# A change to a kernel

A Trainium2 kernel in raw Bass. Each change is traced through the code before it is run; then its result is given, and at the end why.

## The inputs

From the reference program:

~~~python
kernel_name = 'mk_decoder_preln_d2_seqx_r8_8fcdd1'
~~~

The reference program's inputs, by name, type and shape:

~~~text
x: float32 [2, 256, 512]
ctx_4096: float32 [2, 512, 512]
L0_xattn_x1_scale: float32 [1]
L0_xattn_x1_zp: float32 [1]
L0_xattn_x2_scale: float32 [1]
L0_xattn_x2_zp: float32 [1]
L0_ffn_w_gate: float32 [1376, 512]
L0_ffn_w_up: float32 [1376, 512]
L0_ffn_w_down: float32 [512, 1376]
L1_attn_freqs_cos: float32 [1, 64]
L1_attn_freqs_sin: float32 [1, 64]
L1_attn_wq: float32 [4096, 512]
L1_attn_wk: float32 [1024, 512]
L1_attn_wv: float32 [1024, 512]
L1_attn_wo: float32 [512, 4096]
L1_attn_k_cache: float32 [128, 32, 8, 128]
L1_attn_v_cache: float32 [128, 32, 8, 128]
L1_attn_block_idx: int32 [16]
L1_xattn_Wq: float32 [1536, 512]
L1_xattn_Wk: float32 [384, 512]
L1_xattn_Wv: float32 [384, 512]
L1_xattn_Wo: float32 [512, 1536]
L1_ffn_gate_w: float32 [512, 8]
L1_ffn_expert_w: float32 [8, 512, 512]
~~~

## The kernel

This version passes the check below. Parts that the changes do not touch are left out, as marked.

~~~python
from contextlib import ExitStack
import numpy as np
import concourse.bass as bass
from concourse import mybir
F32, BF16, U32, I32 = mybir.dt.float32, mybir.dt.bfloat16, mybir.dt.uint32, mybir.dt.int32
U16 = mybir.dt.uint16
F8, FR = mybir.dt.float8e4, mybir.dt.float32r
ALU, ACT, AX = mybir.AluOpType, mybir.ActivationFunctionType, mybir.AxisListType
P = 128
B, S, D = 2, 256, 512
TOK = B * S
RT = TOK // P
KT = D // P
CTX = 512
TOPK = int(np.log(D))
LAGS = TOPK - 1
HALF = D // 2 + 1
MX = 32
INTER = 1376
IT = -(-INTER // P)
IP = IT * P
ROUND = 1.5 * 2.0 ** 23
EXPONENT = 0x7F800000
EXPONENT16 = 0x7F80
TINY = 2.0 ** -100
HD1, NH1, KV1 = 128, 32, 8
BLK, NSEL = 32, 16
HD2, NH2, KV2 = 96, 16, 4
GH = 4
KEYS = 768
KK = KEYS // P
NEXP = 8
UNITS = GH * RT
PK = GH * HD2 // P
PIECE = HD2 // PK
Q_UNITS = {5: (0, 0, KT), 8: (1, 0, KT), 11: (2, 0, KT), 14: (3, 0, KT // 2), 15: (3, KT // 2, KT)}
V_UNITS = {6: (0, 0, 3), 7: (0, 3, 6), 9: (1, 0, 3), 10: (1, 3, 6), 12: (2, 0, 3), 13: (2, 3, 6)}
NEW_V_UNITS = {0: 2, 1: 3}
Q_UNITS2 = {2: (2, 0, KT // 2), 3: (2, KT // 2, KT), 9: (0, 0, KT), 12: (1, 0, KT)}
V_UNITS2 = {7: (0, 0, 3), 8: (0, 3, 6), 10: (1, 0, 3), 11: (1, 3, 6), 13: (2, 0, 3), 14: (2, 3, 6)}
WO_UNITS2 = {4: (0,), 5: (1, 2), 6: (3,)}
Q_OUT2 = {10: 0, 13: 1}
Q_HI2 = {11: 0, 14: 1}
Q_SPLIT2 = {12: 0, 15: 1}
V_OUT2 = {9: 0, 12: 1, 15: 2}
Q_OUT = {6: 0, 9: 1, 12: 2}
Q_HI = {7: 0, 10: 1, 13: 2}
Q_SPLIT = {8: 0, 11: 1, 14: 2}
V_OUT = {8: 0, 11: 1, 14: 2}
# ... lines 50 to 55 stand in the diff
    es = ExitStack()
    with es:
        def sb(name, shape, dt=F32):
            return es.enter_context(nc.sbuf_tensor(name, shape, dt))
        def sem(name):
            return es.enter_context(nc.semaphore(name))
        X = sb("X", [P, RT, D])
        h_base = nc.sbuf_base
        H = sb("H", [P, RT, D])
        ht_base = nc.sbuf_base
        HT = sb("HT", [P, KT, TOK])
        base2 = nc.sbuf_base
        arena2 = sb("arena2", [P, B * KEYS * KV2 + B * KK * KV2 * HD2])
        identf = sb("identf", [P, P])
        identb = sb("identb", [P, P], BF16)
        onesb = sb("onesb", [P, P], BF16)
        minus_half = sb("minus_half", [P, RT])
        qconst = sb("qconst", [P, 5])
        stats = sb("stats", [P, RT, 6])
        mean_var = sb("mean_var", [P, RT, 2])
        neg_mean = sb("neg_mean", [P, RT])
        parts2 = sb("parts2", [P, RT, D // 64])
        var_eps = sb("var_eps", [P, RT])
        rstd = sb("rstd", [P, RT])
        qs = sb("qs", [P, 4])
        inv_s = sb("inv_s", [P, 2])
        s12 = sb("s12", [P, 1])
        dz = sb("dz", [P, 2])
        dzs = sb("dzs", [P, 2])
        dconst = sb("dconst", [P, 1])
        rowsum = sb("rowsum", [P, RT])
        cs = sb("cs", [P, 2])
        rope_k = sb("rope_k", [P, 2])
        rope_q = sb("rope_q", [P, 2])
        rowbase = sb("rowbase", [P, RT], I32)
        top8 = sb("top8", [P, RT, 8])
        top_at = sb("top_at", [P, RT, 8], U32)
        tapv = sb("tapv", [P, RT, TOPK])
        tapw = sb("tapw", [P, RT, TOPK])
        tapm = sb("tapm", [P, RT])
        tapoff = sb("tapoff", [P, RT, LAGS], U32)
        blkamax = sb("blkamax", [P, IP // MX])
        blkinv = sb("blkinv", [P, IP // MX])
        blkscale = sb("blkscale", [P, IP // MX])
        nmax = sb("nmax", [P, 4])
        psum_exp = sb("psum_exp", [P, 4])
        rsum = sb("rsum", [P, 4])
        gw = sb("gw", [P, KT, NEXP])
        iota8i = sb("iota8i", [P, NEXP], I32)
        iota8 = sb("iota8", [P, NEXP])
        logit = sb("logit", [P, RT, NEXP])
        gate_at = sb("gate_at", [P, RT, 2])
        gate_p = sb("gate_p", [P, 2, RT])
        gate_e = sb("gate_e", [P, RT])
        wexp = sb("wexp", [P, RT, NEXP])
        wexp2 = sb("wexp2", [P, RT, NEXP])
        bidx = sb("bidx", [1, NSEL], I32)
# ... lines 113 to 167 left out
                       HT[:].rearrange("p k t -> p (k t)")[:, IP:IP + 3 * IP // 8].bitcast(BF16))
        WQ8 = at(71680, 2 * IP, BF16).rearrange("p (i n) -> p i n", i=2)
        CTXT = at(77312, 2048).rearrange("p (k t) -> p k t", k=KT)
        CQ = at(86016, 4096, BF16).rearrange("p (b k f) -> p b k f", b=B, k=KT)
        EWK = at(94208, KT * KV2 * HD2).rearrange("p (k c) -> p k c", k=KT)
        EWV = at(100352, KT * KV2 * HD2).rearrange("p (k c) -> p k c", k=KT)
        CN = at(34048, 1024).rearrange("p (k f) -> p k f", k=2)
        HQT = at(34048, 2048, BF16).rearrange("p (k t) -> p k t", k=KT)
        CSD = at(38144, 1024).rearrange("p (b f) -> p b f", b=B)
        SG = [at(38144, IP), at(24576, IP)]
        I8 = at(43776, IP, F8)
        IQ = at(45184, IP, BF16)
        HQ = at(65536, 2048, BF16).rearrange("p (r f) -> p r f", r=RT)
        IQT = at(69632, IP, BF16).rearrange("p (k t) -> p k t", k=IT)
        H8 = at(72448, D, F8)
        HQ_COPY = at(42240, 2048, BF16).rearrange("p (r f) -> p r f", r=RT)
        WGU = at(106688, KT * 2 * IP, BF16).rearrange("p (k c) -> p k c", k=KT)
        WD = at(106688 + KT * 2 * IP * 2, IT * D, BF16).rearrange("p (k o) -> p k o", k=IT)
        WQ = at(86016, 2048).rearrange("p (j k c) -> p j k c", j=GH, k=KT)
        WO = at(94208, 2048).rearrange("p (j o) -> p j o", j=GH)
        QTH = parts_at("QTH", base + 102400, 2048).rearrange("p (j t) -> p j t", j=GH)
        OTH = parts_at("OTH", base + 110592, 2048).rearrange("p (j t) -> p j t", j=GH)
        VS1 = at(118784, KK * HD1).rearrange("p (k c) -> p k c", k=KK)
        VSL = parts_at("VSL", base + 118784, KK * HD1).rearrange("p (k c) -> p k c", k=KK)
        VSH = parts_at("VSH", base + 121856, KK * HD1).rearrange("p (k c) -> p k c", k=KK)
        VH2 = parts_at("VH2", base + 118784, B * KK * HD2).rearrange("p (i c) -> p i c", c=HD2)
        WQ2 = at(86016, PK * KT * P).rearrange("p (j k c) -> p j k c", j=PK, k=KT)
        WQL2 = parts_at("WQL2", base + 86016, PK * KT * P).rearrange("p (j k c) -> p j k c", j=PK, k=KT)
        V2_PIECES = ((0, 4), (4, 9), (9, 12))
        V2_AT = (base + 123392, base + 92160, base2 + 40960)
        VL2 = [parts_at(f"VL2_{i}", V2_AT[i], (b - a) * HD2).rearrange("p (i c) -> p i c", c=HD2)
               for i, (a, b) in enumerate(V2_PIECES)]
        VR2 = [at(123392, 4 * HD2), at(92160, 5 * HD2), at2(40960, 3 * HD2)]
        VR2 = [v.rearrange("p (i c) -> p i c", c=HD2) for v in VR2]
        def values_lo(i):
            n = [a <= i < b for a, b in V2_PIECES].index(True)
            return VL2[n][:, i - V2_PIECES[n][0], :]
        PTH = parts_at("PTH", base + 61440, 2 * KK * TOK).rearrange("p (i k t) -> p i k t", i=2, k=KK)
        PTL = parts_at("PTL", base + 24576, 2 * KK * TOK).rearrange("p (i k t) -> p i k t", i=2, k=KK)
        HTH = parts_at("HTH", base + 124928, 2048).rearrange("p (k t) -> p k t", k=KT)
        QT = at(133120, 2048).rearrange("p (j t) -> p j t", j=GH)
        KCL = parts_at("KCL", base, 4096).rearrange("p (b g t) -> p b g t", b=NSEL, g=KV1)
        KNL = parts_at("KNL", base + 16384, 2048).rearrange("p (g t) -> p g t", g=KV1)
        EKL = parts_at("EKL", base, EKSIZE, HD2).rearrange("p (h b t) -> p h b t", h=KV2, b=B)
        WQL = parts_at("WQL", base + 86016, 2048).rearrange("p (j k c) -> p j k c", j=GH, k=KT)
        WOL = parts_at("WOL", base + 94208, 2048).rearrange("p (j o) -> p j o", j=GH)
        QTL = parts_at("QTL", base + 133120, 2048).rearrange("p (j t) -> p j t", j=GH)
        HTL = parts_at("HTL", h_base, 2048).rearrange("p (k t) -> p k t", k=KT)
        OTL = parts_at("OTL", ht_base, 2048).rearrange("p (j t) -> p j t", j=GH)
        PS = es.enter_context(nc.psum_tensor("PS", [P, 8, 512], F32))
        def bank(n):
            return PS[:, n, :]
        def bankb(n):
            return PS[:, n, :].bitcast(BF16)
        SC = [PS[:, 0:2, :].rearrange("p a n -> p (a n)"), PS[:, 2:4, :].rearrange("p a n -> p (a n)")]
        B_PT, B_OT, B_MISC = (4, 5), 6, 7
# ... lines 224 to 230 stand in the diff
            vn_out0 vn_out1 vr_in v_hi v_ready pt_hi w2_in w2_hi w2_ready
            ek_in spilled kch_ready kcl_ready w_hi w_ready ht_hi ht_lo q_raw q_hi ot_hi exw_hi exw_ready
            wkv_in wk_in wo_in exw_in0 exw_in1 h2_out out_done
            consts ident rowbase_done iota_done pool_chain act_chain dve_chain
            ln_stats ln_mean ln_squared ln_var ln_rstd h_ready ht_psum ht_act ht_dve
            dft_psum sq_ready power_ready corr_psum tap_diff tap_exp off_ready tapw_ready dg_ready tap_psum tap_added
            qs_ready dzs_ready row_summed row_const h_act cn_used csum_psum csum_used q1_ready at_psum at_ready b_psum b_used
            wexp_ready wx_shifted tops_ready amax_ready step_ready magic_ready caps_ready wq_capped wq8_ready wt_psum wt_ev ectx_psum ectx_ev
            ht0_psum ht0_ready hq_ready hqt_psum hqt_ready gate_psum up_psum tanh_ready up_used sg_free iq_ready iqt_psum iqt_ready
            down_psum down_used
            ot_half ot_half_hi ot_half_ev q_moved ot_moved q_psum q_cos q_ready vn_psum vn_ev
            sc_ready nmax_ready exp_done rsum_ready pn_ready pt_psum pt_out1 pt_out0 ot_psum ot_ev
            y_psum y_added
            lg_psum lg_diff lg_exp me_psum me_added""".split()
        s = {n: sem(n) for n in names}
        wq_in = [sem(f"wq_in{j}") for j in range(GH)]
        tap_in = [sem(f"tap_in{r}") for r in range(RT)]
        h2 = nc.dram_tensor("h2", (TOK, 2 * D), F32, kind="Internal").ap()
        ek_dram = nc.dram_tensor("ek_dram", (HD2, KV2 * B, CTX), F32, kind="Internal").ap()
        ev_dram = nc.dram_tensor("ev_dram", (P, B, KK * KV2 * HD2), F32, kind="Internal").ap()
        v_dram = nc.dram_tensor("v_dram", (KEYS, KV1 * HD1), F32, kind="Internal").ap()
        h2_flat = h2.rearrange("a (b o) -> (a b) o", o=1)
        NCH = IT
        CHUNKS = [2 * D] * NCH + [IP] * (D // P)
        CONTEXT_AT = {0: (0,), 2: (1, 2), 3: (3,), 4: (4,), 5: (5,), 6: (6,), 7: (7,), 13: (8, 9)}
        CONTEXT_LATE = ((10, 11, 12), (13, 14, 15))
        TAPS_AT = {9: 0, 10: 1, 11: 2, 12: 3}
        KPAIRS = KV1 // 2
        def weight_chunk(c):
            return WX[c % 4][:, 0:CHUNKS[c]]
        def chunk_blocks(c):
            return (2, D // MX) if c < NCH else (1, IP // MX)
        def interleaved(ap, c):
            t, _ = chunk_blocks(c)
            return ap.rearrange("p (t e b) -> p t e b", t=t, e=MX)
        def tops(c):
            n, (t, _) = CHUNKS[c], chunk_blocks(c)
            half, quarter = (top_scratch[int(c >= NCH)][:, a:b] for a, b in ((0, n // 2), (n // 2, 3 * n // 4)))
            return [ap.rearrange("p (t e b) -> p t e b", t=t, e=MX >> i + 1) for i, ap in enumerate((half, quarter))]
        def of_blocks(ap, c):
            t, b = chunk_blocks(c)
            return ap[:, 0:t * b].rearrange("p (t b) -> p t b", t=t)
        def repeated(ap, c):
            t, b = chunk_blocks(c)
            return of_blocks(ap, c).unsqueeze(2).broadcast_to([P, t, MX, b])
        def weight_magic(c):
            return grid_chunks[int(c >= NCH)][:, c % 2 * IP:c % 2 * IP + CHUNKS[c]]
        def q_weights(G, j):
            if isinstance(G, int) and G in (0, KV1):
                return 2 * GH * G + j + 1
            return 2 * GH * G - GH + j + 1
        def o_weights(g, last):
            return 2 * GH * g + (2 if last else 3) * GH
        WQ_SPLIT = {0: 0, 3: 1, 6: 2, 9: 3}
        WO_SPLIT = {10: 0, 11: 1, 12: 2, 13: 3}
        def tap_diagonal(r, k):
# ... lines 287 to 289 left out
        def norm_steps(stage):
            return stage if stage < 4 else 2 * stage - 3
# ... lines 292 to 301 left out
        def _(sp):
# ... lines 303 to 470 left out
        def _(pool):
            pool.memset(identf[:], 0.0).then_inc(s["pool_chain"], 1)
# ... lines 473 to 478 left out
            for m in (identf, identb):
# ... lines 480 to 485 left out
            def layer_norm(stage, halves=range(2)):
                if stage < 3:
                    pool.wait_ge(s["ln_var"], stage + 1)
                    pool.tensor_tensor(rstd[:], var_eps[:], minus_half[:], ALU.pow).then_inc(s["ln_rstd"], 1)
                    return
                for half in halves:
                    rows = slice(2 * half, 2 * half + 2)
                    pool.wait_ge(s["ln_var"], norm_steps(stage) + half + 1)
# ... lines 494 to 567 left out
        def _(act):
# ... lines 569 to 579 left out
            def squared(stage):
                act.wait_ge(s["ln_mean"], stage + 1)
# ... lines 582 to 606 left out
            def tap_diagonals(r):
# ... lines 608 to 613 left out
                for k in range(TOPK):
                    act.activation(tap_diagonal(r, k), identf[:], ACT.Copy, scale=tapw[:, r, k:k + 1])\
# ... lines 616 to 846 left out
            for n in range(KV2):
                act.wait_ge(s["vn_psum"], 4 + n + 1)
                act.activation(EK[:, n, :, CTX:KEYS], bank(n)[0:HD2, :].rearrange("p (b t) -> p b t", b=B),
                               ACT.Copy).then_inc(s["vn_ev"], 1)
            for j in range(PK):
                act.wait_ge(s["q_psum"], KPAIRS + NH1 + j + 1)
                act.activation(QT[:, j, :], bank(4 + j), ACT.Copy, scale=float(HD2) ** -0.5)\
                   .then_inc(s["q_raw"], heads_done(KV1, j))
            def new_values_out2(r):
                act.wait_ge(s["vn_psum"], 8 + r + 1)
                act.activation(VNEW2[:, r, :], bank(V_BANKS[r])[:, 0:KV2 * HD2], ACT.Copy)\
                   .then_inc(s["vn_ev"], 1)
            def first_experts_hi():
                for e in range(2):
                    act.wait_ge(s[f"exw_in{e}"], 16)
                    act.activation(fr(EXWH[:, e]), EXW[:, e], ACT.Copy).then_inc(s["exw_hi"], 1)
            attention(KV1, KV2, False, HD2, new_values_out2, first_experts_hi)
            transposed(3)
            act.wait_ge(s["lg_diff"], 1)
            act.activation(gate_e[:], gate_e[:], ACT.Exp).then_inc(s["lg_exp"], 1)
            def expert_hi(i, e):
                act.wait_ge(s[f"exw_in{e}"], 16 * (i + 1))
                act.activation(fr(EXWH[:, e]), EXW[:, e], ACT.Copy).then_inc(s["exw_hi"], 1)
            with act.Fori(1, NEXP // 2) as i:
                for e in range(2):
                    expert_hi(i, e)
        @block.vector
        def _(dve):
            chain = [0]
            def step(ins):
                chain[0] += 1
                ins.then_inc(s["dve_chain"], 1)
                dve.wait_ge(s["dve_chain"], chain[0])
            def layer_norm(stage, first=None, second=None):
                if stage < 3:
                    def summed(out):
                        step(dve.tensor_reduce(parts2[:], parts.rearrange("p r (b e) -> p r b e", e=8),
                                               AX.X, ALU.add))
                        step(dve.tensor_reduce(out, parts2[:], AX.X, ALU.add))
                    for r in range(RT):
                        ins = dve.tensor_reduce(parts[:, r, :], X[:, r, :].rearrange("p (b e) -> p b e", e=8),
                                                AX.X, ALU.add)
                    step(ins)
                    summed(mean_var[:, :, 0])
                    dve.tensor_scalar(neg_mean[:], mean_var[:, :, 0], -1.0 / D, None, ALU.mult)\
                       .then_inc(s["ln_mean"], 1)
                    step(dve.tensor_scalar(mean_var[:, :, 0], mean_var[:, :, 0], 1.0 / D, None, ALU.mult))
                    if first:
                        first()
                    for r in range(RT):
                        dve.wait_ge(s["ln_squared"], RT * stage + r + 1)
                        ins = dve.tensor_reduce(parts[:, r, :], H[:, r, :].rearrange("p (b e) -> p b e", e=8),
                                                AX.X, ALU.add)
                    step(ins)
                    summed(var_eps[:])
                    dve.tensor_scalar(var_eps[:], var_eps[:], 1.0 / D, 1e-5, ALU.mult, ALU.add)\
                       .then_inc(s["ln_var"], 1)
# ... lines 904 to 910 stand in the diff
                        dve.wait_ge(s["ln_rstd"], norm_steps(stage) + r // 2 + 1)
                    dve.tensor_scalar(H[:, r, :], X[:, r, :], mean_var[:, r, 0:1], rstd[:, r:r + 1],
                                      ALU.subtract, ALU.mult).then_inc(s["h_ready"], 1)
            def row_stats(stage, r):
                dve.bn_stats(stats[:, r, :], X[:, r, :]).then_inc(s["ln_stats"], 1)
                if r % 2:
                    dve.wait_ge(s["ln_stats"], RT * (stage - 3) + r + 1)
                    for i in (r - 1, r):
                        ins = dve.bn_aggr(mean_var[:, i, :], stats[:, i, :])
                    step(ins)
                    dve.tensor_scalar(var_eps[:, r - 1:r + 1], mean_var[:, r - 1:r + 1, 1], 1e-5, None, ALU.add)\
                       .then_inc(s["ln_var"], 1)
            def transposed(i):
                c0 = S if i == 1 else 0
                for k in (1, 3):
                    dve.wait_ge(s["ht_psum"], KT * i + k + 1)
                    dve.tensor_copy(HT[:, k, c0:TOK], bank(k)[:, c0:TOK]).then_inc(s["ht_dve"], 1)
                if i:
                    for k in range(KT):
                        dve.wait_ge(s["ht_hi"], KT * (i - 1) + k + 1)
                        dve.tensor_tensor(fr(HTL[:, k, :]), HT[:, k, :], HTH[:, k, :], ALU.subtract)\
                           .then_inc(s["ht_lo"], 1)
            def block_scale(src, nb, down):
                step(dve.tensor_reduce(blkamax[:, 0:nb], src, AX.X, ALU.max, apply_absolute_value=True))
                a = blkamax[:, 0:nb].bitcast(U32)
                step(dve.tensor_scalar(a, a, EXPONENT, None, ALU.bitwise_and))
                step(dve.tensor_scalar(blkscale[:, 0:nb], blkamax[:, 0:nb], TINY, down, ALU.max, ALU.mult))
                step(dve.reciprocal(blkinv[:, 0:nb], blkscale[:, 0:nb]))
            def weight_exponents(c):
                dve.wait_ge(s[f"wx_in{c % 4}"], 16 * (c // 4 + 1))
                halves = weight_chunk(c).bitcast(U16).rearrange("p (n h) -> p n h", h=2)
                dve.tensor_scalar(weight_magic(c).bitcast(U16), halves[:, :, 1], EXPONENT16, None, ALU.bitwise_and)\
                   .then_inc(s["wexp_ready"], 1)
            def weight_shifted(c):
                w = weight_chunk(c)
                dve.wait_ge(s["magic_ready"], c + 1)
                dve.scalar_tensor_tensor(w, weight_magic(c), ROUND / 2, w, ALU.mult, ALU.subtract)\
                   .then_inc(s["wx_shifted"], 1)
            def weight_top(c):
                if c >= 2:
                    dve.wait_ge(s["caps_ready"], 2 * (c - 1))
                dve.wait_ge(s["tops_ready"], 2 * c + 2)
                dve.tensor_reduce(of_blocks(block_top[c % 2], c), tops(c)[1].rearrange("p t e b -> p t b e"),
                                  AX.X, ALU.max).then_inc(s["amax_ready"], 1)
            def weight_halves(c, i):
                src = tops(c)[0] if i else interleaved(weight_magic(c), c)
                n = MX >> i + 1
                if i:
                    dve.wait_ge(s["tops_ready"], 2 * c + 1)
                else:
                    dve.wait_ge(s["wexp_ready"], c + 1)
                dve.tensor_tensor(tops(c)[i], src[:, :, 0:n, :], src[:, :, n:2 * n, :], ALU.max)\
                   .then_inc(s["tops_ready"], 1)
            def weight_rounded(c):
                dve.wait_ge(s["wx_shifted"], c + 1)
                if c >= 2:
                    dve.wait_ge(s["wt_psum"], c - 1 if c - 2 < NCH else NCH + 2 * (c - 2 - NCH) + 2)
# ... lines 968 to 1134 left out
            for r in range(RT):
# ... lines 1136 to 1141 left out
                if r == RT - 1:
                    normalised(3, (0, 1))
# ... lines 1144 to 1164 left out
            def attention(first, groups, rotated, hd, first_rows, last_queries, prepare):
# ... lines 1166 to 1188 left out
                    dve.tensor_tensor(X[:, r, :], X[:, r, :], bank(bk), ALU.add).then_inc(s["y_added"], 1)
                    if r == RT - 1:
                        dve.wait_ge(s["y_added"], RT * (G + 1))
                def group(g, tail, last):
                    for u in range(UNITS):
                        U = UNITS * g + u
                        if first and tail:
                            for r in WO_UNITS2.get(u - 1, ()):
                                output_added(g - 1, r, Y_BANKS2[r])
                        if tail and u == (2 if first else 1):
                            head_out(g - 1, GH - 1)
                        if tail and u == (5 if first else 3):
                            queries_lo(g, tiles - 1)
                        if u in q_split and not last:
                            queries_lo(g + 1, q_split[u])
                        scored = not (last and u >= UNITS - 2)
                        if scored:
                            row_max(U + 2, (u + 2) % 4, u % 2)
                        cols = slice(u % 4 * P, (u % 4 + 1) * P)
                        for half in range(2):
                            ks = slice(3 * half, 3 * half + 3)
                            dve.wait_ge(s["pt_hi"], 2 * U + half + 1)
                            dve.tensor_tensor(fr(PTL[:, (u // 4) % 2, ks, cols]),
                                              bank(B_PT[half])[:, 0:3 * P].rearrange("p (k c) -> p k c", k=3),
                                              PTH[:, (u // 4) % 2, ks, cols], ALU.subtract)\
                               .then_inc(s[f"pt_out{half}"], 1)
                        if scored:
                            row_sum(U + 2, (u + 2) % 4)
                        head = (g, GH - 1) if tail and u == 0 else (g + 1, Q_OUT[u]) if u in Q_OUT and not last else None
                        if first_rows and not tail and BEGUN + u < len(FIRST_TILES):
                            first_rows(BEGUN + u)
                        if rotated and head:
                            queries_out(*head)
                        if u in v_out:
                            head_out(g, v_out[u])
                        if tail and not first and 2 <= u < 2 + RT:
                            output_added(g - 1, u - 2, Y_BANKS[u - 2])
                row_max(UNITS * first, 0, 0)
                row_max(UNITS * first + 1, 1, 1)
                row_sum(UNITS * first, 0)
                row_sum(UNITS * first + 1, 1)
                if last_queries:
                    last_queries()
                group(first, False, False)
                with dve.Fori(first + 1, first + groups - 1) as g:
                    group(g, True, False)
                group(first + groups - 1, True, True)
                if first:
                    prepare()
                n = 2 if first else 1
                for half, (hi, ev, count) in enumerate((("ot_half_hi", "ot_half_ev", n),
                                                        ("ot_hi", "ot_ev", GH * (first + groups)))):
                    cols = slice(half * S, (half + 1) * S)
                    dve.wait_ge(s[hi], count)
                    dve.tensor_tensor(fr(OTL[0:hd, GH - 1, cols]), bank(LAST_OT[half])[0:hd, cols],
                                      OTH[0:hd, GH - 1, cols], ALU.subtract).then_inc(s[ev], 1)
                for r in range(RT):
# ... lines 1246 to 1251 stand in the diff
                kind, n = FIRST_TILES[p]
                if kind == "k":
                    dst, hi, lo = (k[:, 2 * n:2 * n + 2, :].rearrange("p g t -> p (g t)") for k in (KN, KNH, KNL))
                else:
                    dst, hi, lo = (q[:, n, :] for q in (QT, QTH, QTL))
                if p == 0:
                    dve.wait_ge(s["spilled"], 32)
                rotate(p, FIRST_BANKS[p], dst, rope_k if kind == "k" else rope_q)
                split_rows(p, lo, dst, hi)
            for p in range(BEGUN):
                first_rows(p)
            def context_keys_lo():
                for h in range(KV2):
                    dve.wait_ge(s["kch_ready"], 4 + h + 1)
                    dve.tensor_tensor(fr(EKL[:, h, :, 0:CTX]), EK[:, h, :, 0:CTX], EKH[:, h, :, 0:CTX], ALU.subtract)\
                       .then_inc(s["kcl_ready"], 1)
            attention(0, KV1, True, HD1, first_rows, None, None)
            layer_norm(4)
            transposed(2)
            context_keys_lo()
            for h in range(KV2):
                dve.wait_ge(s["vn_ev"], 4 + h + 1)
                raw, hi, lo = (k[:, h, :, CTX:KEYS] for k in (EK, EKH, EKL))
                step(dve.tensor_copy(fr(hi), raw))
                dve.tensor_tensor(fr(lo), raw, hi, ALU.subtract).then_inc(s["kcl_ready"], 1)
            def first_queries(j):
                split_rows(KPAIRS + NH1 + j, QTL[:, j, :], QT[:, j, :], QTH[:, j, :], heads_done(KV1, j))
            for j in range(PK - 1):
                first_queries(j)
            def expert_lo(n, e):
                dve.wait_ge(s["exw_hi"], n + 1)
                dve.tensor_tensor(fr(EXWL[:, e]), EXW[:, e], EXWH[:, e], ALU.subtract).then_inc(s["exw_ready"], 1)
            def first_experts_lo():
                expert_lo(0, 0)
                expert_lo(1, 1)
            attention(KV1, KV2, False, HD2, None, lambda: first_queries(PK - 1), first_experts_lo)
            layer_norm(5)
            transposed(3)
            dve.wait_ge(s["lg_psum"], 1)
            step(dve.tensor_copy(logit[:], bank(4)[:, 0:RT * NEXP].rearrange("p (r e) -> p r e", r=RT)))
            for r in range(RT):
                ins = dve.max(top8[:, r, :], logit[:, r, :])
            step(ins)
            for r in range(RT):
                ins = dve.max_index(top_at[:, r, :], top8[:, r, :], logit[:, r, :])
            step(ins)
            dve.tensor_copy(gate_at[:], top_at[:, :, 0:2])
            dve.tensor_tensor(gate_e[:], top8[:, :, 1], top8[:, :, 0], ALU.subtract).then_inc(s["lg_diff"], 1)
            dve.wait_ge(s["lg_exp"], 1)
            step(dve.tensor_scalar(gate_p[:, 0, :], gate_e[:], 1.0, None, ALU.add))
            step(dve.reciprocal(gate_p[:, 0, :], gate_p[:, 0, :]))
            step(dve.tensor_tensor(gate_p[:, 1, :], gate_e[:], gate_p[:, 0, :], ALU.mult))
            for r in range(RT):
                dve.tensor_scalar(wexp[:, r, :], iota8[:], gate_at[:, r, 0:1], gate_p[:, 0, r:r + 1],
                                  ALU.is_equal, ALU.mult)
                ins = dve.tensor_scalar(wexp2[:, r, :], iota8[:], gate_at[:, r, 1:2], gate_p[:, 1, r:r + 1],
                                        ALU.is_equal, ALU.mult)
            step(ins)
            step(dve.tensor_tensor(wexp[:], wexp[:], wexp2[:], ALU.add))
            def two_experts(i, last):
                for e in range(2):
                    for r in range(RT):
                        dve.wait_ge(s["me_psum"], RT * (2 * i + e) + r + 1)
                        dve.scalar_tensor_tensor(X[:, r, :], bank(4 * e + r), wexp[:, r, bass.ds(2 * i + e, 1)],
                                                 X[:, r, :], ALU.mult, ALU.add).then_inc(s["me_added"], 1)
                    dve.wait_ge(s["me_added"], RT * (2 * i + e + 1))
                    if not last:
                        expert_lo(2 * i + e + 2, e)
            two_experts(0, False)
            with dve.Fori(1, NEXP // 2 - 1) as i:
                two_experts(i, False)
            two_experts(NEXP // 2 - 1, True)
        @block.tensor
        def _(pe):
            def transposed(i, rows=range(RT)):
                for r in rows:
                    pe.wait_ge(s["h_ready"], RT * (i and i + 2) + r + 1)
                    for k in range(KT):
                        mm = pe.transpose(bank(k)[:, r * P:(r + 1) * P], H[:, r, k * P:(k + 1) * P], identf[:])
                        if r == RT - 1:
# ... lines 1332 to 1337 stand in the diff
            def context_step(n):
                b, m = divmod(n, 8)
                pe.wait_ge(s["ctxt_in"], 16 * (b + 1))
                if n >= 2:
                    pe.wait_ge(s["ectx_ev"], n - 1)
                for k in range(KT):
                    if m < 4:
                        mm = pe.matmul(bank(6 + n % 2)[0:HD2, :], EWK[:, k, m * HD2:(m + 1) * HD2], CTXT[:, k, :],
                                       start=k == 0, stop=k == KT - 1)
                    else:
                        mm = pe.matmul(bank(6 + n % 2)[:, 0:KV2 * HD2], CTXT[:, k, (m - 4) * P:(m - 3) * P],
                                       EWV[:, k, :], start=k == 0, stop=k == KT - 1)
                mm.then_inc(s["ectx_psum"], 1)
            steps = [0]
            def weight_step(c):
                pe.wait_ge(s["wq8_ready"], c + 1)
                parts = [(0, 8)] if c < NCH else [(0, 8), (8, IT)]
                for k0, k1 in parts:
                    w = steps[0]
                    if w >= 2:
                        pe.wait_ge(s["wt_ev"], w - 1)
                    bb = bankb(4 + w % 2)
                    for n in range(k0, k1):
                        col = (n % KT) * 2 + n // KT if c < NCH else n - k0
                        mm = pe.transpose(bb[:, col * P:(col + 1) * P], WQ8[:, c % 2, n * P:(n + 1) * P], identb[:])
                    mm.then_inc(s["wt_psum"], 1)
                    steps[0] += 1
            pe.wait_ge(s["ident"], 2)
            transposed(0)
            ht_ready(0)
            pe.wait_ge(s["dft_in"], 48)
            for m in range(KT):
                for k in range(KT):
                    mm = pe.matmul(bank(m), dft_sb[:, k, m, :], HT[:, k, :], start=k == 0, stop=k == KT - 1)
                mm.then_inc(s["dft_psum"], 1)
            weight_step(0)
            pe.wait_ge(s["ew_in"], 32)
            for n in CONTEXT_AT[0]:
                context_step(n)
            weight_step(1)
            pe.wait_ge(s["power_ready"], 2)
            for r in range(RT):
                o, rows = bank(r)[:, 0:HALF], slice(r * P, (r + 1) * P)
                pe.matmul(o, SQ[:, 0, rows], idft_sb[:, 0, :], start=True, stop=False)
                pe.matmul(o, SQ[:, 1, rows], idft_sb[:, 1, :], start=False, stop=False)
                pe.matmul(o, SQ[0:1, 2, rows], nyq_sb[0:1, :], start=False, stop=True).then_inc(s["corr_psum"], 1)
            def taps(r):
                pe.wait_ge(s["dg_ready"], TOPK * (r + 1))
                pe.wait_ge(tap_in[r], 16 * LAGS)
                for k in range(TOPK):
                    src = H[:, r, :] if k == LAGS else G[r][:, k, :]
                    mm = pe.matmul(bank(r), tap_diagonal(r, k), src, start=k == 0, stop=k == LAGS)
                mm.then_inc(s["tap_psum"], 1)
            for c in range(2, len(CHUNKS)):
                weight_step(c)
                if c in TAPS_AT:
                    taps(TAPS_AT[c])
# ... lines 1395 to 1457 left out
            def down(r):
                if r:
                    pe.wait_ge(s["down_used"], r)
                pe.matmul(bank(7), identf[:], X[:, r, :], start=True, stop=False)
# ... lines 1462 to 1520 left out
            def attention(first, groups, hd, keys, new_values, first_product=None):
# ... lines 1522 to 1605 left out
                def group(g, tail, last):
                    for u in range(UNITS):
# ... lines 1608 to 1620 left out
                        for half in range(2):
# ... lines 1622 to 1624 left out
                            for k in range(3):
                                c = 3 * half + k
                                mm = pe.transpose(bank(B_PT[half])[:, k * P:(k + 1) * P],
                                                  PR[:, u % 4, c * P:(c + 1) * P], identf[:])
# ... lines 1629 to 1657 left out
                                pe.wait_ge(s["y_added"], RT * g)
                            head_values(g, *V_UNITS[u])
                scores(first, UNITS * first, 0, 0)
                scores(first, UNITS * first + 1, 1, 1)
                v_steps = 8 if first else 0
                for n in range(2 if first else 0):
                    pe.wait_ge(s["q_ready"], KPAIRS + GH * first + n + 1)
                    new_values(n, V_BANKS[n])
                if first_product:
                    first_product(BEGUN)
                group(first, False, False)
                with pe.Fori(first + 1, first + groups - 1) as g:
                    group(g, True, False)
                g = first + groups - 1
                group(g, True, True)
                pe.wait_ge(s["exp_done"], UNITS * (g + 1))
                pe.wait_ge(s["y_added"], RT * g)
                for r in range(RT):
                    project_out(g, r, LAST_BANKS[r], range(GH - 1), last=True)
                last_head_values(g)
                pe.wait_ge(s["ot_half_ev"], 2 if first else 1)
                for r in range(RT):
                    if r == RT // 2:
                        pe.wait_ge(s["ot_ev"], GH * (g + 1))
                    project_out(g, r, LAST_BANKS[r], range(GH - 1, GH), last=True)
            def first_product(p):
                kind, n = FIRST_TILES[p]
                if p < 2:
                    pe.wait_ge(s["vn_ev"], 3 + p)
                elif p == 3:
                    pe.wait_ge(s["down_used"], RT)
                elif p > 3:
                    pe.wait_ge(s["q_raw"], p - 1)
                if kind == "k":
                    new_keys1(n, FIRST_BANKS[p])
                else:
                    project_q(n, 0, FIRST_BANKS[p], HD1)
            transposed(1, (2, 3))
            first_product(0)
            ht_ready(1)
            pe.wait_ge(s["ht_lo"], KT)
            for p in range(1, BEGUN):
                first_product(p)
            def new_values2(r, bk):
                for k in range(KT):
                    rows = slice(r * P, (r + 1) * P)
                    mm = product(bank(bk)[:, 0:KV2 * HD2], HTH[:, k, rows], HTL[:, k, rows], WV2H[:, k, :],
                                 WV2L[:, k, :], k == 0, k == KT - 1)
                mm.then_inc(s["vn_psum"], 1)
            pe.wait_ge(s["q_ready"], 2)
            pe.wait_ge(s["kcl_ready"], 4)
            def keys1(g, b, part):
                gs = bass.ds(g, 1)
                if part == 0:
                    return [k[:, :, gs, :].rearrange("p b a t -> p b (a t)") for k in (KCH, KCL)]
                return [k[:, gs, :].rearrange("p a t -> p (a t)") for k in (KNH, KNL)]
            def keys2(g, b, part):
# ... lines 1715 to 1720 stand in the diff
            for n in range(KV2):
                for k in range(KT):
                    if n == 0:
                        pe.wait_ge(s["ht_lo"], KT + k + 1)
                    heads = slice(n * HD2, (n + 1) * HD2)
                    mm = product(bank(n)[0:HD2, :], WK2H[:, k, heads], WK2L[:, k, heads], HTH[:, k, :], HTL[:, k, :],
                                 k == 0, k == KT - 1)
                mm.then_inc(s["vn_psum"], 1)
            for j in range(PK):
                project_q(j, KV1, 4 + j, HD2)
            pe.wait_ge(s["vn_ev"], 8)
            pe.wait_ge(s["kcl_ready"], 12)
# ... lines 1733 to 1738 stand in the diff
            for r in range(RT):
                for k in range(KT):
                    mm = pe.matmul(bank(4)[:, r * NEXP:(r + 1) * NEXP], HT[:, k, r * P:(r + 1) * P], gw[:, k, :],
                                   start=k == 0, stop=k == KT - 1)
            mm.then_inc(s["lg_psum"], 1)
            pe.wait_ge(s["ht_lo"], 3 * KT)
            def two_experts(i, banks_used):
                for e in range(2):
                    pe.wait_ge(s["exw_ready"], 2 * i + e + 1)
                    if e == 1 and not banks_used:
                        pe.wait_ge(s["lg_diff"], 1)
                    for r in range(RT):
                        if banks_used:
                            pe.wait_ge(s["me_added"], RT * (2 * i - 2 + e) + r + 1)
                        for k in range(KT):
                            rows = slice(r * P, (r + 1) * P)
                            mm = product(bank(4 * e + r), HTH[:, k, rows], HTL[:, k, rows], EXWH[:, e, k, :],
                                         EXWL[:, e, k, :], k == 0, k == KT - 1)
                        mm.then_inc(s["me_psum"], 1)
            two_experts(0, False)
            with pe.Fori(1, NEXP // 2) as i:
                two_experts(i, True)
def tables():
    n = np.arange(D)
    f = np.arange(D // 2)
    fwd = np.empty((D, D))
    fwd[:, :D // 2] = np.cos(2 * np.pi * np.outer(n, f) / D)
    fwd[:, D // 2:] = np.sin(2 * np.pi * np.outer(n, f) / D)
    fwd[:, D // 2] = np.cos(np.pi * n)
    lag = np.arange(HALF)
    inv = np.cos(2 * np.pi * np.outer(f, lag) / D) * np.where(f == 0, 1, 2)[:, None] / D
    nyq = (np.cos(np.pi * lag) - 1)[None, :] / D
    fwd = fwd.reshape(KT, P, KT, P).transpose(1, 0, 2, 3)
    inv = inv.reshape(2, P, HALF).transpose(1, 0, 2)
    return fwd.astype(np.float32), inv.astype(np.float32), nyq.astype(np.float32)
def kernel(**inputs):
    import numpy as _np
    import concourse.bacc as _bacc
    from concourse import mybir as _mybir
    from concourse.bass_utils import run_bass_kernel_spmd as _run
    a = {k: _np.asarray(v) for k, v in inputs.items()}
    def tiled(w):
        return w.reshape(-1, P, w.shape[1]).transpose(1, 0, 2)
    def halves(w):
        return _np.concatenate([w[..., 0::2], w[..., 1::2]], -1)
    def per_head(w, hd):
        w = w.reshape(-1, GH, hd, KT, P).transpose(0, 1, 4, 3, 2)
        return w
    def packed(w, axis):
        heads = _np.split(w, GH, axis)
        pieces = _np.split(heads[GH - 1], PK, axis)
        return _np.concatenate([t for j in range(PK) for t in (heads[j], pieces[j])], axis)
    def interleaved(w, axis):
        w = _np.moveaxis(w, axis, 0)
        w = w.reshape(-1, MX, *w.shape[1:]).swapaxes(0, 1).reshape(w.shape)
        return _np.moveaxis(w, 0, axis)
    def padded(w, rows, cols):
# ... lines 1796 to 1835 left out
~~~

## The check

Each version is built for the chip and then run in the instruction-level simulator with its race detector on. The run must end, and the outputs must be finite and agree with the reference within bounds. A version can fail by a data race, a semaphore race, a deadlock, NaN or inf, wrong values, a read of memory that it has not written, or a refusal by the build. The simulator fills memory that was never written with NaN and refuses most reads of bytes that still belong to an earlier tile.

## Change 1, to the kernel above

~~~diff
--- before.py
+++ after.py
@@ -50,6 +50,7 @@
 FIRST_TILES = (("k", 0), ("q", 0), ("q", 1), ("k", 1), ("q", 2), ("q", 3), ("k", 2), ("k", 3))
 FIRST_BANKS = (4, 5, 6, 7, 6, 7, 6, 7)
 BEGUN = 3
+KEPT = 13
 Q_AT = tuple(FIRST_TILES.index(("q", j)) for j in range(GH))
 def decoder_kernel(nc, x, ctx, ctx_t, qscale, wgu, wd, dft, idft, nyq, freqs, wq1, wk1, wv1, wo1,
                    kcache, vcache, block_idx, wq2, wk2, wv2, wo2, gate_w, expert_w, out):
@@ -224,7 +225,7 @@
         Y_BANKS = (7, 6, 7, 6)
         Y_BANKS2 = (6, 7, 6, 7)
         V_BANKS = (4, 5, 6, 7)
-        LAST_BANKS = (7, 0, 1, 2)
+        LAST_BANKS = (0, 1, 2, 7)
         LAST_OT = (B_OT, 3)
         names = """x_in qs_in dft_in freqs_in gw_in bidx_in ctxn_in ctxt_in ew_in wx_in0 wx_in1 wx_in2 wx_in3 kc_in vc_in
             wq_rounded cn_scaled cn_clipped
@@ -904,7 +905,7 @@
                     if second:
                         second()
                     dve.wait_ge(s["ln_rstd"], stage + 1)
-                normalised(stage, range(2 if stage == 2 else RT))
+                normalised(stage, range(2 if stage >= 4 else 0, 2 if stage == 2 else RT))
             def normalised(stage, rows):
                 for r in rows:
                     if stage >= 3 and r % 2 == 0:
@@ -1246,6 +1247,8 @@
                     output_added(first + groups - 1, r, LAST_BANKS[r])
                     dve.wait_ge(s["y_added"], RT * (first + groups - 1) + r + 1)
                     row_stats(5 if first else 4, r)
+                    if r == 2:
+                        normalised(5 if first else 4, (0, 1))
             normalised(3, (2, 3))
             transposed(1)
             def first_rows(p):
@@ -1332,6 +1335,9 @@
                             mm.then_inc(s["ht_psum"], 1)
                         elif r == rows[-1]:
                             mm.then_inc(s["ht0_psum"], 1)
+            def clock_kept():
+                for _ in range(KEPT):
+                    pe.matmul(bank(5)[:, 0:P], identf[:], identf[:], start=True, stop=True)
             def ht_ready(i):
                 pe.wait_ge(s["ht_act"], 2 * (i + 1))
                 pe.wait_ge(s["ht_dve"], 2 * (i + 1))
@@ -1715,6 +1721,7 @@
                 c0, c1 = ((0, 512), (512, KEYS))[part]
                 return [k[:, bass.ds(g - KV1, 1), b, c0:c1].rearrange("p a t -> p (a t)") for k in (EKH, EKL)]
             attention(0, KV1, HD1, keys1, None, first_product)
+            clock_kept()
             transposed(2)
             ht_ready(2)
             pe.wait_ge(s["w2_ready"], 1)
@@ -1733,6 +1740,7 @@
             pe.wait_ge(s["q_ready"], KPAIRS + NH1 + 1)
             pe.wait_ge(s["w2_ready"], 2)
             attention(KV1, KV2, HD2, keys2, new_values2)
+            clock_kept()
             transposed(3)
             ht_ready(3)
             pe.wait_ge(s["gw_in"], 16)
~~~

### Trace

1. Hunks in order.
 - `KEPT = 13` is a new constant.
 - `LAST_BANKS` goes from (7,0,1,2) to (0,1,2,7), so the last output rows 0..3 use those PSUM banks.
 - `normalised(stage, range(...))`: stages 4 and 5 cover rows 2, 3 only.
 - DVE attention: at r == 2, `normalised(5 if first else 4, (0, 1))` reads X, mean_var, rstd, writes H, raises `h_ready`.
 - `clock_kept`: 13 PE matmuls of identf by identf into bank 5, columns 0..127.
 - `clock_kept()` is called after each attention on PE, before `transposed(2)` and `transposed(3)`.

2. Row ranges. Stages 0, 1: range(0,4). Stage 2: range(0,2), as before. Stage 4: range(2,4); rows 0, 1 come from the attention. attention(0) has first=0 and picks 4; attention(KV1) picks 5, agreeing with the `layer_norm(4)` and `layer_norm(5)` that follow. Each stage still gives four `h_ready` increments in row order. PE waits `RT * (i and i + 2) + r + 1`, so 17..20 for i=2 and 21..24 for i=3. The counts match.

3. Can the early wait on `ln_rstd` hang? norm_steps(4)=5, so r=0 waits 6. `row_stats(4, 1)` already raised `ln_var` at r=1, to 6; Pool's half 0 waits norm_steps(4)+0+1 = 6 and then computes the pow. Stage 5: norm_steps 7, wait 8, Pool waits 8. Row 2 later waits 7 (or 9), raised after r=3. Row 1 has no wait of its own but shares half 0. The half-0 pow needs nothing from row 3. Pool's instructions ahead of that call are left out, so nothing printed shows a cycle.

4. Are the inputs of the early normalise settled? X rows 0, 1: DVE has waited `y_added` for rows 0, 1, 2. mean_var rows 0, 1 went through `step(ins)`. rstd columns 0..1 follow from `ln_rstd`; Pool's later half writes columns 2..3 only.

5. H shares bytes with HTL (`parts_at("HTL", h_base, 2048)`; H is RT*D = 2048 floats). Could PE still be reading HTL? Its readers up to this point are the projections of q, k and v. The last group projects nothing for a following group, and the DVE side has `not last` on that work. At r == 2 row 2's product is complete, and the Trainium skill's TensorE page says matmuls start and complete in program order, so every projection issued earlier has finished. PE's remaining work may be row 3's `project_out`; its body is left out, but it is the output product, whose operand OTL lies at ht_base and WOL at base+94208, not in H. The DVE's own HTL writes in `transposed` are long past: PE consumed them.

6. Bank reuse by the early transposes. `transposed(2)` row 0 now needs only h_ready 17, and writes banks 0..3. With rows 0..2 of output in banks 0, 1, 2, could DVE still be reading them? Row 0's normalise follows `dve.wait_ge(s["y_added"], ... + r + 1)` at r=2, so all three `output_added` reads are complete. Bank 3 holds LAST_OT half 1; PE waited `ot_ev` GH*(g+1) before row 2's last product, and DVE waited `ot_hi` first. Row 3 sits in bank 7, which none of these transposes writes. With the old tuple, row 3 would have been in bank 2; the reorder removes that clash.

7. Bank 7 afterwards: row 2 of the transpose waits for normalise row 2, behind the r=3 `y_added` wait. Every later bank-7 write by PE comes after that.

8. First writes into the reordered banks: `exp_done` UNITS*(g+1) and `y_added` RT*g precede the whole loop, so score banks 0..2 and bank 7 are free whichever row comes first. Each row's two `project_out` pieces stay in one bank, with different banks for different rows.

9. clock_kept in bank 5. Who else touches it? B_PT[1] is 5: ACT and DVE read the transposed probabilities. DVE waits `pt_hi` for each read, so ACT's copy is done; DVE's PTL subtract precedes its `ot_ev` operations in a strict FIFO queue, and PE waited for `ot_ev`. The last head product also needs PTL. No reader of bank 5 remains. Later uses, such as `project_q(j, KV1, 4 + j)` and expert e=1, r=1, are PE writes behind it in order, starting their own groups. Logits use bank 4.

10. Operand legality: fp32 identf, 128 partitions, 128 columns, fp32 PSUM output, within one bank; `down` already uses identf as stationary operand. start and stop are both True, so no old accumulation matters, and the values are never read.

11. Weighing. The riskiest new access is row 0's transpose into banks 0..3 while row 3's sum is still being read; the bank-7 placement plus the r=2 `y_added` wait closes it. The H over HTL overwrite is closed by PE order. The left-out Pool order remains a small doubt. The forecast is a pass.

Verdict before the run: it passes the check (chance of passing: 88 in 100).

### Result

The version passed the check.

## Why change 1 passed

A near version failed with a data race:

~~~text
PsumBankConflict: PSUM bank conflict (core 0): PE WRITE(PS) and the earlier DVE READ(PS) both use PSUM bank 2, partitions 0-31, and nothing orders them: the earlier instruction is DVE instruction #1061 and engine PE is only synchronized with DVE instructions through #1059.
Prior Instruction I-4328 : DVE TensorTensor wait:S[y_psum]>=32 out=[dt.float32@X_set+1536:[[2048, 128], [1, 512]]] in=[dt.float32@X_set+1536:[[2048, 128], [1, 512]], dt.float32@PS_set+1024:[[4096, 128], [1, 512]]] op=AluOpType.add  update:S[y_added]++1
[cut]
~~~

From that version to this one:

~~~diff
--- before.py
+++ after.py
@@ -226,5 +226,5 @@
         Y_BANKS2 = (6, 7, 6, 7)
         V_BANKS = (4, 5, 6, 7)
-        LAST_BANKS = (7, 0, 1, 2)
+        LAST_BANKS = (0, 1, 2, 7)
         LAST_OT = (B_OT, 3)
         names = """x_in qs_in dft_in freqs_in gw_in bidx_in ctxn_in ctxt_in ew_in wx_in0 wx_in1 wx_in2 wx_in3 kc_in vc_in
~~~

The easiest place to break is the early normalise. `if r == 2: normalised(5 if first else 4, (0, 1))` raises `h_ready` for row 0 before DVE issues `output_added` for row 3. PE's `transposed(2)` needs only that count for row 0, and it writes `bank(k)` for k = 0..3.

`LAST_BANKS = (0, 1, 2, 7)` keeps this right. Row 3's sum lies in bank 7, which none of these transposes writes. Rows 0 to 2 lie in banks 0, 1 and 2, and `dve.wait_ge(s["y_added"], RT * (first + groups - 1) + r + 1)` at r = 2 completes their reads before the normalise. PE's later use of bank 7 comes behind normalised rows 2 and 3, which follow row 3's own `y_added` wait.

The near version had `(7, 0, 1, 2)`. Its message names a DVE add at X_set+1536, which is row 3, reading PS_set+1024, which is bank 2. PE was synchronized only through #1059, and the read is #1061. The PE writer is cut from the message; it is likely row 0's transpose with k = 2. The PSUM page states the rule: two engines must be kept apart per bank and quadrant.

The kernel before the change used `(7, 0, 1, 2)` safely, because it normalised only after every row was added.

The trace in hindsight. The forecast was right. Step 6 decided it: it named row 3 in bank 2 under the old tuple, which is the conflict the near version reported. Recounted: `h_ready` waits 17..20 and 21..24, `ln_rstd` waits 6 and 8, then 7 and 9.

Step 2's four increments per stage hold in print for stages 4 and 5; stage 2's remaining rows are in left-out lines. Step 3's Pool order, step 5's list of late HTL readers and step 9's claim that the last head product needs PTL also rest on left-out lines. The pass settles these doubts for the simulator only; the chip was not run.

To carry over. When a consumer is released before a loop's last row is finished, list the PSUM banks of the rows still to be read and compare them with every bank the released work writes.
